# A change to a kernel

A Trainium2 kernel in raw Bass for eight cores. Each change is traced through the code before it is run; then its result is given, and at the end why.

## The inputs

From the reference program:

~~~python
kernel_name = 'mk_seq_postln_d1_jaxref_1024_a810b8'
def setup_inputs(seed: int = 0):
    np.random.seed(seed)
    _w = jnp.asarray
    def _L0_attn_setup():
        import jax, jax.numpy as jnp
        import numpy as np
        D_MODEL = 1024
        NUM_HEADS = 16
        B, S = (1, 4096)
        key = jax.random.key(seed)
        kx, kq, kk, kv, ko = jax.random.split(key, 5)
        std = (1.0 / D_MODEL) ** 0.5
        def trunc(k):
            return std * jax.random.truncated_normal(k, -3.0, 3.0, (D_MODEL, D_MODEL), dtype=jnp.float32)
        return {'x': jax.random.normal(kx, (B, S, D_MODEL), dtype=jnp.float32), 'W_Q': trunc(kq), 'W_K': trunc(kk), 'W_V': trunc(kv), 'W_O': trunc(ko)}
    _L0_attn_in = _L0_attn_setup()
    def _L0_ffn_setup():
        import jax, jax.numpy as jnp
        import numpy as np
        DIM = 1024
        HID = 2816
        E = 8
        TOP_K = 2
        EPS = 1e-06
        def _rmsnorm(x, w):
            var = jnp.mean(jnp.square(x), axis=-1, keepdims=True)
            return x * jax.lax.rsqrt(var + EPS) * w
        key = jax.random.key(seed)
        ks = jax.random.split(key, 5)
        x = jax.random.normal(ks[0], (4, 2048, DIM), dtype=jnp.float32)
        norm_weight = jnp.ones((DIM,), dtype=jnp.float32)
        router_weight = jax.random.normal(ks[1], (E, DIM), dtype=jnp.float32) * 0.02
        gate_up_weight = jax.random.normal(ks[2], (E, 2 * HID, DIM), dtype=jnp.float32) * (0.02 / np.sqrt(E))
        down_weight = jax.random.normal(ks[3], (E, DIM, HID), dtype=jnp.float32) * (0.02 / np.sqrt(E))
        residual_alpha = jnp.float32(1.0)
        return {'x': x, 'norm_weight': norm_weight, 'router_weight': router_weight, 'gate_up_weight': gate_up_weight, 'down_weight': down_weight, 'residual_alpha': residual_alpha}
    _L0_ffn_in = _L0_ffn_setup()
    _d = {
        "L0_attn_x": _L0_attn_in["x"],
        "L0_attn_W_Q": _L0_attn_in["W_Q"],
        "L0_attn_W_K": _L0_attn_in["W_K"],
        "L0_attn_W_V": _L0_attn_in["W_V"],
        "L0_attn_W_O": _L0_attn_in["W_O"],
        "L0_ffn_norm_weight": _L0_ffn_in["norm_weight"],
        "L0_ffn_router_weight": _L0_ffn_in["router_weight"],
        "L0_ffn_gate_up_weight": _L0_ffn_in["gate_up_weight"],
        "L0_ffn_down_weight": _L0_ffn_in["down_weight"],
        "L0_ffn_residual_alpha": _L0_ffn_in["residual_alpha"],
    }
    _x0 = _d["L0_attn_x"]
    _d["L0_attn_x"] = jax.random.normal(jax.random.fold_in(jax.random.key(seed), 1), (4, 4096, 1024), dtype=_x0.dtype)
    del _x0
    return _d
~~~

## The kernel

This version passes the check below. Parts that the changes do not touch are left out, as marked.

~~~python
import numpy as np
import concourse.bass as bass
import concourse.mybir as mybir
from concourse.bass_utils import run_bass_kernel_spmd
F32 = mybir.dt.float32
BF16 = mybir.dt.bfloat16
I32 = mybir.dt.int32
AF = mybir.ActivationFunctionType
ALU = mybir.AluOpType
AX = mybir.AxisListType
D = 1024
S = 4096
B = 4
HID = 2816
E = 8
TOK = 2048
HC = HID // 128
NT = TOK // 128
# ... lines 19 to 23 left out
STEPS = [(s, k, p) for s in range(4) for k, p in enumerate(steps_of(s))]
NST = len(STEPS)
S0 = [sum(len(steps_of(x)) for x in range(s)) for s in range(5)]
NPAIR = 8
# ... lines 28 to 31 left out
LAST_TILES = [[], [0, 1], [2, 3, 4, 5], [6, 7, 8, 9, 10, 11]]
PARTS = {"K": 4, "Q": 4, "V": 4, "W": 4}
def tile_units(tt):
    out = [("W", 0, 2 * tt), ("T", 0, 2 * (tt - 2)), ("W", 0, 2 * tt + 1), ("T", 0, 2 * (tt - 2) + 1), ("L", 0, tt - 3)]
# ... lines 36 to 42 stand in the diff
            out.append((w[0], j + 1, 8 * (j % 2) + int(w[1:]) if w[0] == "V" else int(w[1:])))
    return out
def plan():
    at = [[] for _ in range(NPAIR * NST)]
    for j in range(NPAIR):
        for s in range(4):
            parts = [(u, q) for u in slot_units(j, s) for q in range(PARTS.get(u[0], 1))]
            steps = list(range(3 if j < NPAIR - 1 else 5, S0[s + 1] - S0[s]))
            for x, p in enumerate(parts):
                at[j * NST + S0[s] + steps[x * len(steps) // len(parts)]].append(p)
    return at
UNITS_AT = plan()
# ... lines 55 to 67 stand in the diff
        out.append(("K", 0, hw))
        if hw % 2 == 0:
            out.append(("Q", 0, hw // 2))
        out += [("V", 0, 2 * hw), ("V", 0, 2 * hw + 1), ("R", 0, hw)]
        if hw % 2 == 0:
            out.append(("R", 0, 8 + hw // 2))
    return out + [("B", 0, 0)]
UNO = {}
UEND = []
for u_ in first_units():
    UNO[u_] = len(UNO)
NFIRST = len(UNO)
for j_ in range(NPAIR):
    for s_, k_, _ in STEPS:
        for u_ in ended_at(j_ * NST + S0[s_] + k_):
            UNO[u_] = len(UNO)
# ... lines 84 to 90 stand in the diff
ROWNO = {u: i for i, u in enumerate(ROWS)}
def token_index(half):
    return np.concatenate([np.arange(128) + 128 * (8 * w + 2 * i + half) for w in range(4) for i in range(4)])
NBIG, NSML = 8, 7
ORDER = [0] + [t for i in range(NSML) for t in (i + 1, NBIG + i)]
# ... lines 96 to 109 stand in the diff
    xo = nc.dram_tensor("xo", [TOK, D], F32, kind="ExternalInput").ap()
    wqk = nc.dram_tensor("wqk", [8 * 128, 2 * D], F32, kind="ExternalInput").ap()
    wv = nc.dram_tensor("wv", [4 * 128, 8 * 256], F32, kind="ExternalInput").ap()
    wo = nc.dram_tensor("wo", [128, 8 * D], F32, kind="ExternalInput").ap()
    am = nc.dram_tensor("am", [128, 256], F32, kind="ExternalInput").ap()
    rtt = nc.dram_tensor("rtt", [128, 8 * E], F32, kind="ExternalInput").ap()
    nwt = nc.dram_tensor("nwt", [128, 8], F32, kind="ExternalInput").ap()
    idn = nc.dram_tensor("idn", [128, 128], F32, kind="ExternalInput").ap()
    blk = nc.dram_tensor("blk", [128, 2], F32, kind="ExternalInput").ap()
    nwb = nc.dram_tensor("nwb", [128, D], F32, kind="ExternalInput").ap()
    alb = nc.dram_tensor("alb", [128, 1], F32, kind="ExternalInput").ap()
    wgu = nc.dram_tensor("wgu", [E * HID, 2 * D], F32, kind="ExternalInput").ap()
    wdn = nc.dram_tensor("wdn", [E * HID, D], F32, kind="ExternalInput").ap()
# ... lines 123 to 129 stand in the diff
    out = nc.dram_tensor("out", [TOK, D], F32, kind="ExternalOutput").ap()
    cur = [(nc.sbuf_base + 63) // 64 * 64]
    def place(name, shape, dt):
        off = (cur[0] + 63) // 64 * 64
        cur[0] = off + int(np.prod(shape[1:])) * (2 if dt == BF16 else 4)
        assert cur[0] <= nc.sbuf_top, name
        return nc.alloc_sbuf_tensor_at(name, shape, dt, offset=off).ap()
    def place_at(name, shape, dt, off):
        assert off + int(np.prod(shape[1:])) * (2 if dt == BF16 else 4) <= nc.sbuf_top, name
        return nc.alloc_sbuf_tensor_at(name, shape, dt, offset=off).ap()
    smalls = place("smalls", [128, 8], F32)
    stat = place("stat", [128, 10 * NT], F32)
    lgs = place("lgs", [128, NT * E], F32)
    cs = place("cs", [128, NCST], F32)
    trib = place("trib", [128, 256], BF16)
# ... lines 145 to 150 stand in the diff
    idb = place("idb", [128, 128], BF16)
    widxs = place("widxs", [128, 15 * NSTG], I32)
    zt = place("zt", [128, 256], BF16)
    cw1 = place("cw1", [128, NT], F32)
    cw2 = place("cw2", [128, NT], F32)
# ... lines 156 to 172 left out
    oW = (cur[0] + 63) // 64 * 64
# ... lines 174 to 176 left out
    oL = (cur[0] + 63) // 64 * 64
    num = place("num", [128, 512], F32)
    den = place("den", [128, 512], F32)
    endA = cur[0]
    cur[0] = oY
    wob = place("wob", [128, 8 * D], BF16)
    xh = [place(f"xh{i}", [128, D], F32) for i in range(8)]
    xot = [place(f"xot{i}", [128, D], F32) for i in range(2)]
    nwsb = place("nwsb", [128, D], F32)
# ... lines 186 to 192 stand in the diff
    xt = [place(f"xt{i}", [128, 8 * 512], BF16) for i in range(2)]
    hid = place("hid", [128, HC * 512], BF16)
    oG = (cur[0] + 63) // 64 * 64
    gu = [place(f"gu{i}", [128, 2 * D], BF16) for i in range(RG)]
    wd = [place(f"wd{i}", [128, D], BF16) for i in range(RW)]
# ... lines 198 to 204 stand in the diff
    zb = [place_at(f"zb{i}", [128, D], F32, oG + 4096 * (9 + i)) for i in range(3)]
    sqd = place_at("sqd", [128, D], F32, oG + 4096 * 12)
    outsb = [place_at(f"outsb{i}", [128, D], F32, oG + 4096 * (13 + i)) for i in range(2)]
    sc = [nc.alloc_psum_tensor(f"sc{i}", [128, 1024], F32).ap() for i in range(2)]
    pa = [nc.alloc_psum_tensor(f"pa{i}", [128, 1024], F32).ap() for i in range(2)]
    pb = [t[:, h * 512:(h + 1) * 512] for t in sc + pa for h in range(2)]
# ... lines 211 to 214 left out
    def sem(name):
        return nc.alloc_semaphore(name=name)
    l_x = [sem(f"l_x{i}") for i in range(8)]
# ... lines 218 to 225 left out
    l_al = sem("l_al")
# ... lines 227 to 229 left out
    l_zero = sem("l_zero")
    l_tri = sem("l_tri")
    l_xres = sem("l_xres")
    l_sc = sem("l_sc")
    l_stg = sem("l_stg")
    l_idb = sem("l_idb")
    l_row = [sem(f"l_row{i}") for i in range(4)]
    l_gu = [sem(f"l_gu{i}") for i in range(RG)]
# ... lines 238 to 245 left out
    p_pv = sem("p_pv")
    p_rank = sem("p_rank")
    p_tr = sem("p_tr")
# ... lines 249 to 259 left out
    a_ue = sem("a_ue")
# ... lines 261 to 264 left out
    v_u1 = sem("v_u1")
# ... lines 266 to 274 left out
    v_xh = sem("v_xh")
    v_ntok = sem("v_ntok")
    v_res = sem("v_res")
# ... lines 278 to 283 stand in the diff
    v_ev = sem("v_ev")
    v_z = sem("v_z")
    v_mean = sem("v_mean")
# ... lines 287 to 301 left out
    def tensor_program(e):
# ... lines 303 to 305 left out
        def unit_part(slot, key, q):
# ... lines 307 to 309 left out
            if q == 0:
                if u >= 2:
                    e.wait_ge(v_u1, u - 1)
                if slot >= 1:
                    e.wait_ge(v_num, 2 * slot)
            if kind == "K" or kind == "Q":
                hw = i if kind == "K" else 2 * i
                c0 = D if kind == "K" else 0
                if q == 0:
                    e.wait_ge(l_wqk[j % 2], 16 * (j // 2 + 1))
                    e.wait_ge(l_x[hw], 16)
# ... lines 321 to 323 left out
            elif kind == "V":
                g = j // 2 if j == 0 else (j + 1) // 2
                if q == 0:
                    e.wait_ge(l_wv[g % 2], 16 * (g // 2 + 1))
                    e.wait_ge(l_x[i // 2], 16)
# ... lines 329 to 342 left out
            elif kind == "T":
                tt, half = i // 2, i % 2
                if i == 0:
                    e.wait_ge(l_idn, 16)
                e.wait_ge(v_xh, tt + 1)
# ... lines 348 to 353 stand in the diff
                    m = e.matmul(o[:, 0:E], xhT[i % 2][:, dc * 128:(dc + 1) * 128], wrt[:, dc * E:(dc + 1) * E],
                                 start=(dc == 0), stop=(dc == 7))
            else:
# ... lines 357 to 366 left out
        def scores(n):
# ... lines 368 to 371 left out
            if i == 0:
                e.wait_ge(v_u1, max(UNO[("K", j, 7)], UNO[("Q", j, 3)]) + 1)
# ... lines 374 to 379 left out
        def values(n):
# ... lines 381 to 386 left out
            if k == 0:
                e.wait_ge(v_u1, UEND[slot - 1] if slot > 0 else NFIRST)
# ... lines 389 to 396 left out
            m.then_inc(p_pv, 1)
        e.wait_ge(v_const, 1)
        for key in first_units():
            unit(-1, key)
        scores(0)
        for n in range(NQK):
# ... lines 403 to 406 left out
            for key, q in UNITS_AT[n]:
                unit_part(4 * j + s, key, q)
            if n > 0:
                values(n - 1)
# ... lines 411 to 422 stand in the diff
                e.wait_ge(v_xt, r)
# ... lines 424 to 430 stand in the diff
        dn = 0
        for i, (base, n) in enumerate(TILES):
            x = xt[i % 2]
            e.wait_ge(v_xt, ROWS0[i + 1])
            for hc in range(HC):
                g = HC * i + hc
                e.wait_ge(l_gu[g % RG], 16 * (g // RG + 1))
# ... lines 438 to 464 left out
    def scalar_program(e):
        def bound(j):
# ... lines 467 to 470 left out
            e.activation(b[:, 2:3], b[:, 1:2], AF.Exp, scale=0.5).then_inc(a_bd, 1)
        def denominator(slot):
# ... lines 473 to 475 left out
            e.activation(den[:, :], den[:, :], AF.Exp, scale=-1.0).then_inc(a_rl, 1)
        def moments(tt):
            e.wait_ge(v_z1, tt + 1)
            if tt >= 1:
                e.wait_ge(a_ssq, tt)
            e.activation(sqd1[:, :], xh[tt % 8][:, :], AF.Square, bias=col(nmean, tt), accum_out=col(ssq, tt)).then_inc(a_ssq, 1)
            e.wait_ge(a_ssq, tt + 1)
            e.activation(col(lnv, tt), col(ssq, tt), AF.Ln, scale=1.0 / D, bias=smalls[:, 0:1]).then_inc(a_lnv, 1)
            e.wait_ge(a_lnv, 2 * tt + 1)
            e.activation(col(rstd, tt), col(lnv, tt), AF.Exp, scale=-0.5).then_inc(a_rstd, 1)
        def normed_moments(tt):
            e.wait_ge(v_var, tt + 1)
# ... lines 488 to 493 stand in the diff
            s, k, parts = STEPS[i]
            w = sum(p[2] for p in parts)
            e.wait_ge(p_qk, n + 1)
            if n >= 3:
                e.wait_ge(p_pv, n - 2)
            if i == 0:
                e.wait_ge(v_bound, j + 1)
            e.activation(pt[n % 3].rearrange("p (h q) -> p h q", h=2)[:, :, 0:w],
                         sc[n % 2].rearrange("p (h q) -> p h q", h=2)[:, :, 0:w], AF.Exp, scale=0.125,
                         bias=bnd[j % 2][:, 3:4]).then_inc(a_exp, 1)
            if k == 3 and n > 3:
# ... lines 505 to 510 stand in the diff
                normed_moments(LN_AT[n - 2])
        if NQK in LN_AT:
            moments(LN_AT[NQK])
        denominator(4 * NPAIR - 1)
# ... lines 515 to 526 stand in the diff
                e.wait_ge(p_g, g + 1)
                if g >= 2:
                    e.wait_ge(v_hid, g - 1)
                e.activation(sil[g % 2][:, 0:nn], pb[g % 2][:, 0:nn], AF.Silu).then_inc(a_sil, 1)
        for tt in range(NT):
# ... lines 532 to 534 left out
            e.activation(sqd[:, :], zb[tt % 3][:, :], AF.Square, bias=rs[0][:, 2 * (tt % 3):2 * (tt % 3) + 1],
                         accum_out=rs[1][:, tt % 3:tt % 3 + 1]).then_inc(a_var, 1)
# ... lines 537 to 541 left out
            e.activation(rs[3][:, tt % 3:tt % 3 + 1], rs[2][:, tt % 3:tt % 3 + 1], AF.Exp, scale=-0.5).then_inc(a_rstd, 1)
# ... lines 543 to 545 left out
            e.activation(outsb[tt % 2][:, :], zb[tt % 3][:, :], AF.Identity, scale=rs[3][:, tt % 3:tt % 3 + 1],
                         bias=rs[4][:, tt % 3:tt % 3 + 1]).then_inc(a_out, 1)
    def vector_program(e):
        steps = [0]
        def step(op):
# ... lines 551 to 556 stand in the diff
        e.memset(smalls[:, 2:3], 1e-12)
        e.memset(smalls[:, 3:4], 2.5e-6)
        for i in range(2):
            e.memset(vv[i].rearrange("p (c w) -> p c w", w=192)[:, :, 64:128], 1.0)
        e.memset(zt[:, :], 0.0)
        e.engine_nop().then_inc(v_const, 1)
        def unit(slot, key):
# ... lines 564 to 567 left out
            if kind == "K":
                if j >= 2:
                    e.wait_ge(p_qk, (j - 1) * NST)
                e.tensor_copy(kT[j % 2][:, i * 512:(i + 1) * 512], o[:, :]).then_inc(v_u1, 1)
            elif kind == "Q":
                if j >= 2:
                    e.wait_ge(p_qk, (j - 1) * NST)
                e.tensor_copy(qT[j % 2][:, i * 512:(i + 1) * 512], o[:, :]).then_inc(v_u1, 1)
            elif kind == "V":
                g = j // 2 if j == 0 else (j + 1) // 2
                if g >= 2:
                    e.wait_ge(p_pv, 2 * (g - 1) * NST)
                e.tensor_copy(vv[g % 2][:, 2 * i * 384:(2 * i + 2) * 384].rearrange("p (c a w) -> p c a w", c=4, a=3)[:, :, 0:3:2, :],
                              o.rearrange("p (c a w) -> p c a w", c=4, a=2)).then_inc(v_u1, 1)
            elif kind == "R":
                if i == 0 and j > 0:
                    e.wait_ge(p_u1, UNO[("B", j - 1, 0)] + 1)
                e.tensor_reduce(kqm[:, i:i + 1], o[0:2, :], axis=AX.X, op=ALU.max).then_inc(v_u1, 1)
                if (kind, i) == LAST_ROW[j > 0]:
                    e.wait_ge(v_u1, u + 1)
# ... lines 588 to 590 left out
                    e.tensor_scalar(kqm[:, 14:16], cs[0:2, C_ID2:C_ID2 + 2], kqm[:, 12:13], None, ALU.mult).then_inc(v_dg, 1)
            elif kind == "B":
                if j >= 2:
                    e.wait_ge(a_exp, (j - 1) * NST)
                e.tensor_reduce(bnd[j % 2][:, 0:1], o[:, 0:2], axis=AX.X, op=ALU.max).then_inc(v_u1, 1)
                e.engine_nop().then_inc(v_bm, 1)
            elif kind == "T":
                tt, half = i // 2, i % 2
# ... lines 599 to 604 stand in the diff
            else:
                tt, half = i // 2, i % 2
                if half == 0:
                    e.wait_ge(l_xo[tt % 2], 16 * (tt // 2 + 1))
                    if tt >= 8:
                        e.wait_ge(l_xres, 16 * (tt - 7))
                        e.wait_ge(p_u1, UNO[("T", 0, 2 * (tt - 8) + 1)] + 1)
                e.scalar_tensor_tensor(xh[tt % 8][:, half * 512:half * 512 + 512], o[:, :], 1.0,
                                       xot[tt % 2][:, half * 512:half * 512 + 512], ALU.mult, ALU.add,
                                       accum_out=col(sA if half == 0 else sB, tt)).then_inc(v_u1, 1)
                if half == 1:
# ... lines 616 to 621 stand in the diff
        def sums_out(slot):
            e.wait_ge(p_pv, slot // 4 * NST + S0[slot % 4 + 1])
            e.tensor_copy(den[0:64, :], pa[slot % 2][64:128, 0:512]).then_inc(v_den, 1)
# ... lines 625 to 628 left out
        def weighted(slot):
# ... lines 630 to 632 left out
            e.tensor_tensor(y_sb[:, j * TOK + s * 512:j * TOK + (s + 1) * 512], num[:, :], den[:, :], ALU.mult).then_inc(v_y, 1)
        def normed(tt):
            e.wait_ge(a_rstd, 2 * tt + 1)
            e.tensor_scalar(col(msq, tt), col(ssq, tt), col(rstd, tt), col(rstd, tt), ALU.mult, ALU.mult).then_inc(v_var, 1)
            e.tensor_scalar(xh[tt % 8][:, :], xh[tt % 8][:, :], col(nmean, tt), col(rstd, tt), ALU.add, ALU.mult).then_inc(v_xh, 1)
        def expert_rows(tt):
            e.wait_ge(a_rstd, 2 * tt + 2)
            e.wait_ge(v_xh, tt + 1)
            e.scalar_tensor_tensor(ntok[:, tt * D:(tt + 1) * D], xh[tt % 8][:, :], col(r2s, tt), nwsb[:, :],
                                   ALU.mult, ALU.mult).then_inc(v_ntok, 1)
        e.wait_ge(l_cst, 16)
        for key in first_units():
# ... lines 645 to 647 left out
        for n in range(NQK):
# ... lines 649 to 651 left out
            for x, (c, q0, w, c0) in enumerate(parts):
                if k >= 8 * s:
# ... lines 654 to 656 left out
                    e.tensor_tensor(p3, p3, amb[:, m0:m0 + 128].unsqueeze(1).to_broadcast([128, 2, 128]), ALU.mult).then_inc(v_msk, 1)
# ... lines 658 to 667 left out
            if j == NPAIR - 1 and s == 0 and k == 3:
                e.wait_ge(l_nw, 16)
                e.wait_ge(l_rt, 32)
                for dc in range(8):
                    e.tensor_scalar(wrt[:, dc * E:(dc + 1) * E], wrt[:, dc * E:(dc + 1) * E], nwtb[:, dc:dc + 1], None, ALU.mult)
            if n - 1 in LN_AT:
# ... lines 674 to 679 stand in the diff
            if n + 1 >= NQK:
                normed(LN_AT[n])
        weighted(4 * NPAIR - 1)
        for n in LN_AT:
            if n + 3 >= NQK:
                expert_rows(LN_AT[n])
        for key in TAIL:
# ... lines 687 to 741 stand in the diff
        low = cs[:, C_LOW:C_LOW + 64].rearrange("p (a b) -> p a b", a=E)
        step(e.tensor_scalar(full, cnt, 512.0, None, ALU.is_ge))
        for k in (1024.0, 1536.0, 2048.0):
            step(e.scalar_tensor_tensor(full, cnt, k, full, ALU.is_ge, ALU.add))
        step(e.scalar_tensor_tensor(rem, full, -512.0, cnt, ALU.mult, ALU.add))
        step(e.scalar_tensor_tensor(key, rem, 8.0, cs[:, C_TIE:C_TIE + E], ALU.mult, ALU.add))
        step(e.tensor_tensor(sq8, key.unsqueeze(1).to_broadcast([128, E, E]), key.unsqueeze(2).to_broadcast([128, E, E]), ALU.is_gt))
        step(e.tensor_reduce(tmp, sq8, axis=AX.X, op=ALU.add))
# ... lines 750 to 758 left out
        step(e.tensor_reduce(cum, sq8, axis=AX.X, op=ALU.add))
        tex = rs[11][:, 8:8 + 15]
# ... lines 761 to 767 left out
        step(e.tensor_reduce(cum, sq8, axis=AX.X, op=ALU.add))
        step(e.tensor_tensor(rw[7][:, 64:120].rearrange("p (a b) -> p a b", a=7), cum.unsqueeze(1).to_broadcast([128, 7, E]),
                             cs[:, C_THR:C_THR + 7].unsqueeze(2).to_broadcast([128, 7, E]), ALU.is_le))
        step(e.tensor_reduce(tex[:, 8:15], rw[7][:, 64:120].rearrange("p (a b) -> p a b", a=7), axis=AX.X, op=ALU.add))
        step(e.tensor_scalar(tex[:, 8:15], tex[:, 8:15], 7.0, None, ALU.min))
        step(e.scalar_tensor_tensor(widxs.rearrange("p (a b) -> p a b", a=15), tex.unsqueeze(2).to_broadcast([128, 15, NSTG]), float(NSTG * 128),
# ... lines 774 to 779 stand in the diff
        step(e.tensor_tensor(dif, tmp, key, ALU.subtract))
        slot = rw[7]
        step(e.tensor_tensor(t3(slot), t3(rank), over_t(lim), ALU.is_ge))
        step(e.tensor_tensor(t3(slot), t3(slot), over_t(dif), ALU.mult))
        step(e.tensor_tensor(t3(slot), t3(slot), over_t(key), ALU.add))
# ... lines 785 to 790 left out
        e.tensor_copy(pos2[:, :], rs[1][:, 0:NT]).then_inc(v_pos, 1)
        def turned_out(i, tq):
            n = TILES[i][1]
            e.wait_ge(p_tr, ROWS0[i] + tq + 1)
            if i >= 2:
                e.wait_ge(p_u, HC * (i - 1))
            e.tensor_copy(xt[i % 2][:, 0:8 * n].rearrange("p (c t) -> p c t", c=8)[:, :, tq * 128:(tq + 1) * 128],
                          turned.rearrange("p (c t) -> p c t", c=8)).then_inc(v_xt, 1)
        for tq in range(4):
            turned_out(0, tq)
        dn = 0
        for i, (base, n) in enumerate(TILES):
            for hc in range(HC):
# ... lines 804 to 806 left out
                if i > 0 and hc == 0:
                    e.wait_ge(p_d, 2 * ROWS0[i])
                e.tensor_mul(hid[:, hc * 512:hc * 512 + n], sil[g % 2][:, 0:n], pb[2 + g % 2][:, 0:n]).then_inc(v_hid, 1)
                if i + 1 < len(TILES) and hc in TURN_AT[0:TILES[i + 1][1] // 128]:
                    turned_out(i + 1, TURN_AT.index(hc))
            for tq in range(n // 128):
                for half in range(2):
# ... lines 814 to 817 left out
                    e.tensor_copy(ev[r % NEV][:, half * 512:half * 512 + 512], pb[4 + dn % 3][:, :]).then_inc(v_ev, 1)
                    dn += 1
        def shift(tt):
            k = tt % 3
            e.wait_ge(a_rstd, 2 * NT + tt + 1)
            e.tensor_tensor(rs[4][:, k:k + 1], rs[0][:, 2 * k:2 * k + 1], rs[3][:, k:k + 1], ALU.mult).then_inc(v_rstd, 1)
        for tt in range(NT):
# ... lines 825 to 834 left out
            e.tensor_scalar(rs[0][:, 2 * k:2 * k + 1], rs[5][:, k:k + 1], -1.0 / D, None, ALU.mult).then_inc(v_mean, 1)
# ... lines 836 to 838 left out
    def gpsimd_program(e):
# ... lines 840 to 843 left out
        def load_x(hw):
            e.dma_start(out=xsb[:, hw * 4096:(hw + 1) * 4096], in_=xw[hw * 128:(hw + 1) * 128, :]).then_inc(l_x[hw], 16)
# ... lines 846 to 860 left out
        e.dma_start(out=trib[:, :], in_=tri[:, :]).then_inc(l_tri, 16)
# ... lines 862 to 864 left out
        def square(key):
# ... lines 866 to 868 left out
            e.wait_ge(v_u1, src + 1)
            if r >= 2:
                e.wait_ge(p_u1, UNO[ROWS[r - 2]] + 1)
            t = kT[j % 2][:, i * 512:(i + 1) * 512] if i < 8 else qT[j % 2][:, (i - 8) * 512:(i - 7) * 512]
            e.tensor_tensor(sq[r % 2][:, :], t, t, ALU.mult).then_inc(g_sq, 1)
        for key in ROWS[0:12]:
            square(key)
        staged = 0
        for n in range(NQK):
            j, i = n // NST, n % NST
            s, k, _ = STEPS[i]
            if n == (NPAIR - 1) * NST:
                e.wait_ge(p_u1, UNO[("K", 7, 7)] + 1)
                e.wait_ge(p_u1, UNO[("Q", 7, 3)] + 1)
                e.dma_start(out=wob.rearrange("p (c n) -> p c n", c=8), in_=wo.rearrange("p (c n) -> p c n", c=8)).then_inc(l_wot, 16)
            while staged < min((n + 1) * 2 * E * NSTG // (NQK - 24), 2 * E * NSTG):
                if n > 0:
                    e.wait_ge(p_pv, n)
                stage(staged)
                staged += 1
            for kind, jn, i in ended_at(n):
                if kind == "K" or kind == "Q":
                    square(("R", jn, i if kind == "K" else 8 + i))
                if (kind, i) == ("Q", 3) and jn <= NPAIR - 2:
                    load_wqk(jn + 1)
# ... lines 894 to 899 stand in the diff
            i, hc = g // HC, g % HC
            if hc in STG:
                k = NSTG * ORDER[i] + STG.index(hc)
                return staged, widxs[:, k:k + 1]
            k = HC * ORDER[i] + hc
            return table, widx[:, k:k + 1]
        def load_gu(g):
            if g >= RG:
                e.wait_ge(p_u, g - RG + 1)
            table, rows = rows_of(g, wgu, wgub)
            e.indirect_dma_start(out=gu[g % RG][:, :], out_offset=None, in_=table,
                                 in_offset=bass.IndirectOffsetOnAxis(ap=rows, axis=0)).then_inc(l_gu[g % RG], 16)
        def load_wd(w):
            if w >= RW:
                i = (w - RW) // HC
                e.wait_ge(p_d, 2 * ROWS0[i + 1])
# ... lines 916 to 932 stand in the diff
                w += 1
# ... lines 934 to 939 stand in the diff
            if tt >= 3:
                e.wait_ge(v_z, tt - 2)
            e.indirect_dma_start(out=y1[tt % 3][:, :], out_offset=None, in_=ys,
                                 in_offset=bass.IndirectOffsetOnAxis(ap=pos1[:, tt:tt + 1], axis=0)).then_inc(l_y1[tt % 3], 16)
            e.indirect_dma_start(out=y2[tt % 3][:, :], out_offset=None, in_=ys,
                                 in_offset=bass.IndirectOffsetOnAxis(ap=pos2[:, tt:tt + 1], axis=0)).then_inc(l_y2[tt % 3], 16)
# ... lines 946 to 954 stand in the diff
        e.wait_ge(p_u1, UNO[("K", 7, 7)] + 1)
        e.wait_ge(p_u1, UNO[("Q", 7, 3)] + 1)
        e.dma_start(out=nwsb[:, :], in_=nwb[:, :]).then_inc(l_nw, 16)
        e.dma_start(out=ident[:, :], in_=idn[:, :]).then_inc(l_idn, 16)
        for i in range(2):
            e.dma_start(out=xot[i][:, :], in_=xo[i * 128:(i + 1) * 128, :]).then_inc(l_xo[i], 16)
        for tt in range(NT):
            if tt + 2 < NT:
                e.wait_ge(v_z1, tt + 1)
# ... lines 964 to 983 stand in the diff
                e.dma_start(out=ys[base + tq * 128:base + (tq + 1) * 128, :], in_=ev[r % NEV][:, :]).then_inc(l_ys[r % NEV], 16)
        e.wait_ge(p_u, HC * len(TILES))
        for tt in range(NT + 2):
            if tt < NT:
# ... lines 988 to 1013 left out
def kernel(L0_attn_x, L0_attn_W_Q, L0_attn_W_K, L0_attn_W_V, L0_attn_W_O,
# ... lines 1015 to 1029 left out
    wdn = np.ascontiguousarray(np.asarray(L0_ffn_down_weight, np.float32).transpose(0, 2, 1)).reshape(E * HID, D)
    cst = np.zeros((128, NCST), np.float32)
    cst[:, C_IOTA:C_IOTA + E] = np.arange(E)
    cst[:, C_TIE:C_TIE + E] = np.arange(E)[::-1]
    cst[:, C_THR:C_THR + 8] = np.arange(8)
# ... lines 1035 to 1040 stand in the diff
    in_maps = []
    for c in range(8):
        b, half = c // 2, c % 2
        own = token_index(half)
        order = np.concatenate([own.reshape(4, 512), token_index(1 - half).reshape(4, 512)], axis=1).reshape(8, 512)
# ... lines 1046 to 1057 left out
~~~

## The check

Each version is built for the chip and then run in the instruction-level simulator with its race detector on. The run must end, and the outputs must be finite and agree with the reference within bounds. A version can fail by a data race, a semaphore race, a deadlock, NaN or inf, wrong values, a read of memory that it has not written, or a refusal by the build. The simulator fills memory that was never written with NaN and refuses most reads of bytes that still belong to an earlier tile.

## Change 1, to the kernel above

~~~diff
--- before.py
+++ after.py
@@ -36,7 +36,7 @@
     return [u for u in out if u[2] >= 0]
 def slot_units(j, s):
     if j == NPAIR - 1:
-        return [u for tt in LAST_TILES[s] for u in tile_units(tt)]
+        return [u for tt in LAST_TILES[s] for u in tile_units(tt) + ([("M", 0, 0)] if tt == 8 else [])]
     out = []
     for w in PAIR_UNITS[s].split():
         if w[0] != "V" or j < NPAIR - 2:
@@ -55,13 +55,19 @@
 def ended_at(n):
     return [u for u, q in UNITS_AT[n] if q == PARTS.get(u[0], 1) - 1]
 LN_AT = {n + 1: u[2] // 2 for n in range(NPAIR * NST) for u in ended_at(n) if u[0] == "W" and u[2] % 2 == 1}
+TOP_AT = max(n for n in range(NPAIR * NST) if ("L", 0, 3) in ended_at(n)) + 1
 TAIL = []
 for tt_ in range(12, 16):
     for u_ in tile_units(tt_):
+        if tt_ == 14 and u_[0] == "L":
+            TAIL.append(("A", 0, 1))
         TAIL.append(u_)
         if u_ == ("W", 0, 2 * tt_) and tt_ > 12:
             TAIL.append(("N", 0, tt_ - 1))
-TAIL += [("T", 0, 28), ("N", 0, 15), ("T", 0, 29), ("L", 0, 13), ("T", 0, 30), ("T", 0, 31), ("L", 0, 14), ("L", 0, 15)]
+        if tt_ == 15 and u_ == ("W", 0, 30):
+            TAIL.append(("M", 0, 1))
+TAIL += [("T", 0, 28), ("N", 0, 15), ("T", 0, 29), ("L", 0, 13), ("A", 0, 2), ("T", 0, 30), ("T", 0, 31), ("L", 0, 14), ("M", 0, 2),
+         ("L", 0, 15), ("A", 0, 3), ("M", 0, 3)]
 def first_units():
     out = []
     for hw in range(8):
@@ -84,7 +90,7 @@
         if k_ == S0[s_ + 1] - S0[s_] - 1:
             UEND.append(len(UNO))
 for u_ in TAIL:
-    if u_[0] != "N":
+    if u_[0] not in "NA":
         UNO[u_] = len(UNO)
 NUNIT = len(UNO)
 ROWS = [u for u in UNO if u[0] == "R"]
@@ -96,14 +102,14 @@
 TILES = [(512 * t, 512) if t < NBIG else (512 * NBIG + 256 * (t - NBIG), 256) for t in ORDER]
 SLOTS = 512 * NBIG + 256 * NSML
 ROWS0 = [sum(n // 128 for _, n in TILES[:i]) for i in range(len(TILES) + 1)]
-RG = 18
+RG = 16
 RW = 28
 NEV = 3
 TURN_AT = [6, 10, 14, 18]
 STG = [hc for hc in range(HC) if hc not in (1, 5, 9, 13, 16, 20)]
 NSTG = len(STG)
-C_IOTA, C_TIE, C_THR, C_HC, C_LOW, C_ID2 = 0, 8, 16, 32, 54, 118
-NCST = 120
+C_IOTA, C_TIE, C_THR, C_HC, C_LOW, C_ID2, C_QP = 0, 8, 16, 32, 54, 118, 120
+NCST = 124
 def build_nc():
     nc = bass.Bass("TRN2", target_bir_lowering=False)
     xw = nc.dram_tensor("xw", [8 * 128, 8 * 512], F32, kind="ExternalInput").ap()
@@ -123,7 +129,7 @@
     cst = nc.dram_tensor("cst", [128, NCST], F32, kind="ExternalInput").ap()
     tri = nc.dram_tensor("tri", [128, 256], F32, kind="ExternalInput").ap()
     xres = nc.dram_tensor("xres", [TOK, D], F32, kind="Internal").ap()
-    xs = nc.dram_tensor("xs", [SLOTS, D], BF16, kind="Internal").ap()
+    xs = nc.dram_tensor("xs", [E * TOK, D], BF16, kind="Internal").ap()
     wgub = nc.dram_tensor("wgub", [E * NSTG * 128, 2 * D], BF16, kind="Internal").ap()
     wdnb = nc.dram_tensor("wdnb", [E * NSTG * 128, D], BF16, kind="Internal").ap()
     ys = nc.dram_tensor("ys", [SLOTS, D], F32, kind="Internal").ap()
@@ -145,6 +151,9 @@
     alsb = place("alsb", [128, 1], F32)
     mbf = place("mbf", [128, NT * E], BF16)
     rs = [place(f"rs{i}", [128, 64], F32) for i in range(12)]
+    xpos1 = place("xpos1", [128, NT], I32)
+    xpos2 = place("xpos2", [128, NT], I32)
+    xidx = place("xidx", [128, 46], I32)
     pos1 = place("pos1", [128, NT], I32)
     pos2 = place("pos2", [128, NT], I32)
     widx = place("widx", [128, 15 * HC], I32)
@@ -186,7 +195,7 @@
     ident = place("ident", [128, 128], F32)
     assert cur[0] <= oY + 8 * 4096 * 2
     ntok = place_at("ntok", [128, NT * D], BF16, oK)
-    rw = [place_at(f"rw{i}", [128, NT * E], F32, oL + 512 * i) for i in range(8)]
+    rw = [place_at(f"rw{i}", [128, NT * E], F32, oW + 8192 + 512 * i) for i in range(8)]
     xhT = [place_at(f"xhT{i}", [128, D], F32, oW + 4096 * i) for i in range(2)]
     sqd1 = place_at("sqd1", [128, D], BF16, oW + 16384)
     cur[0] = oY
@@ -198,7 +207,7 @@
     ev = [place(f"ev{i}", [128, D], F32) for i in range(NEV)]
     sil = [place(f"sil{i}", [128, 512], F32) for i in range(2)]
     xrow = [place(f"xrow{i}", [128, D], BF16) for i in range(4)]
-    assert cur[0] <= oL
+    assert cur[0] <= oW + 8192
     y1 = [place_at(f"y1_{i}", [128, D], F32, oG + 4096 * i) for i in range(3)]
     y2 = [place_at(f"y2_{i}", [128, D], F32, oG + 4096 * (3 + i)) for i in range(3)]
     xr = [place_at(f"xr{i}", [128, D], F32, oG + 4096 * (6 + i)) for i in range(3)]
@@ -278,6 +287,8 @@
     v_lg = sem("v_lg")
     v_m = sem("v_m")
     v_idx = sem("v_idx")
+    v_xp = sem("v_xp")
+    v_xi = sem("v_xi")
     v_pos = sem("v_pos")
     v_xt = sem("v_xt")
     v_hid = sem("v_hid")
@@ -348,6 +359,12 @@
                 for b in range(4):
                     m = e.transpose(o[:, b * 128:(b + 1) * 128],
                                     xh[tt % 8][:, half * 512 + b * 128:half * 512 + (b + 1) * 128], ident[:, :])
+            elif kind == "M":
+                if i == 0:
+                    e.wait_ge(l_tri, 16)
+                e.wait_ge(v_m, i + 1)
+                e.matmul(o[:, 0:32], trib[:, 0:128], mbf[:, i * 32:i * 32 + 32], start=True, stop=True)
+                m = e.matmul(o[:, 32:64], trib[:, 128:256], mbf[:, i * 32:i * 32 + 32], start=True, stop=True)
             elif kind == "L":
                 e.wait_ge(v_u1, UNO[("T", 0, 2 * i + 1)] + 1)
                 for dc in range(8):
@@ -411,12 +428,8 @@
         values(NQK - 1)
         e.wait_ge(a_exp, NQK)
         for key in TAIL:
-            if key[0] != "N":
+            if key[0] not in "NA":
                 unit(32, key)
-        e.wait_ge(l_tri, 16)
-        e.wait_ge(v_m, 1)
-        e.matmul(pb[4][:, 0:128], trib[:, 0:128], mbf[:, :], start=True, stop=True).then_inc(p_rank, 1)
-        e.matmul(pb[5][:, 0:128], trib[:, 128:256], mbf[:, :], start=True, stop=True).then_inc(p_rank, 1)
         def turn(r):
             e.wait_ge(l_row[r % 4], 16 * (r // 4 + 1))
             if r > 0:
@@ -424,7 +437,7 @@
             for dc in range(8):
                 m = e.transpose(turned[:, dc * 128:(dc + 1) * 128], xrow[r % 4][:, dc * 128:(dc + 1) * 128], idb[:, :])
             m.then_inc(p_tr, 1)
-        e.wait_ge(v_pos, 1)
+        e.wait_ge(v_u1, NUNIT)
         e.wait_ge(l_idb, 16)
         for r in range(ROWS0[1]):
             turn(r)
@@ -488,6 +501,9 @@
             e.activation(col(lnm, tt), col(msq, tt), AF.Ln, scale=1.0 / D, bias=smalls[:, 1:2]).then_inc(a_lnv, 1)
             e.wait_ge(a_lnv, 2 * tt + 2)
             e.activation(col(r2s, tt), col(lnm, tt), AF.Exp, scale=-0.5).then_inc(a_rstd, 1)
+        def exponentials(g):
+            e.wait_ge(v_lg, g + 1)
+            e.activation(rw[1][:, g * 32:g * 32 + 32], rw[0][:, g * 32:g * 32 + 32], AF.Exp).then_inc(a_ue, 1)
         bound(0)
         for n in range(NQK):
             j, i = n // NST, n % NST
@@ -505,6 +521,8 @@
                 denominator(4 * j + s - 1)
             if (s, k) == (3, 22) and j < NPAIR - 1:
                 bound(j + 1)
+            if n == TOP_AT:
+                exponentials(0)
             if n in LN_AT:
                 moments(LN_AT[n])
             if n - 2 in LN_AT:
@@ -515,12 +533,13 @@
         for n in LN_AT:
             if n + 2 >= NQK:
                 normed_moments(LN_AT[n])
-        for tt in range(12, 16):
-            moments(tt)
-            normed_moments(tt)
+        for key in TAIL:
+            if key[0] == "A":
+                exponentials(key[2])
+            elif key[0] == "W" and key[2] % 2 == 1:
+                moments(key[2] // 2)
+                normed_moments(key[2] // 2)
         n = 2 * NT
-        e.wait_ge(v_lg, 1)
-        e.activation(rw[1][:, :], rw[0][:, :], AF.Exp).then_inc(a_ue, 1)
         for i, (base, nn) in enumerate(TILES):
             for hc in range(HC):
                 g = HC * i + hc
@@ -551,6 +570,12 @@
             steps[0] += 1
             op.then_inc(v_step, 1)
             e.wait_ge(v_step, steps[0])
+        def t3(a):
+            return a.rearrange("p (t e) -> p t e", e=E)
+        iota = cs[:, C_IOTA:C_IOTA + E]
+        rank, mk1, mk2 = rw[0], rw[4], rw[5]
+        cnt = rs[11][:, 40:40 + E]
+        e.memset(rs[11][:, :], 0.0)
         e.memset(ones2[:, :], 1.0)
         e.memset(smalls[:, 0:1], 1e-5)
         e.memset(smalls[:, 1:2], 1e-6)
@@ -599,6 +624,23 @@
                 if tt >= 2:
                     e.wait_ge(p_u1, UNO[("L", 0, tt - 2)] + 1)
                 e.tensor_copy(xhT[tt % 2][:, half * 512:half * 512 + 512], o[:, :]).then_inc(v_u1, 1)
+            elif kind == "M":
+                for t in range(4):
+                    e.tensor_tensor(rank[:, (4 * i + t) * E:(4 * i + t + 1) * E], o[:, t * E:(t + 1) * E], cnt, ALU.add)
+                    m = e.tensor_tensor(cnt, cnt, o[:, 32 + t * E:32 + (t + 1) * E], ALU.add)
+                    if t < 3:
+                        step(m)
+                m.then_inc(v_u1, 1)
+                e.wait_ge(v_u1, u + 1)
+                a = slice(32 * i, 32 * i + 32)
+                step(e.scalar_tensor_tensor(t3(rw[7][:, a]), iota.unsqueeze(1).to_broadcast([128, 4, E]), float(TOK), t3(rank[:, a]),
+                                            ALU.mult, ALU.add))
+                step(e.tensor_tensor(rw[1][:, a], rw[7][:, a], rw[4][:, a], ALU.mult))
+                step(e.tensor_tensor(rw[2][:, a], rw[7][:, a], rw[5][:, a], ALU.mult))
+                step(e.tensor_reduce(rs[6][:, 4 * i:4 * i + 4], t3(rw[1][:, a]), axis=AX.X, op=ALU.add))
+                step(e.tensor_reduce(rs[7][:, 4 * i:4 * i + 4], t3(rw[2][:, a]), axis=AX.X, op=ALU.add))
+                step(e.tensor_copy(xpos1[:, 4 * i:4 * i + 4], rs[6][:, 4 * i:4 * i + 4]))
+                e.tensor_copy(xpos2[:, 4 * i:4 * i + 4], rs[7][:, 4 * i:4 * i + 4]).then_inc(v_xp, 1)
             elif kind == "L":
                 e.wait_ge(a_rstd, 2 * i + 2)
                 e.tensor_scalar(lgs[:, i * E:(i + 1) * E], o[:, 0:E], col(r2s, i), None, ALU.mult).then_inc(v_u1, 1)
@@ -616,6 +658,29 @@
                     e.wait_ge(v_u1, u + 1)
                     step(e.tensor_scalar(col(nmean, tt), col(sA, tt), col(sB, tt), -1.0 / D, ALU.add, ALU.mult))
                     e.engine_nop().then_inc(v_z1, 1)
+        def top_two(g):
+            def over4(a):
+                return a.unsqueeze(2).to_broadcast([128, 4, E])
+            a, t = slice(32 * g, 32 * g + 32), slice(4 * g, 4 * g + 4)
+            lg, sh, u, eq, cand, mk1, mk2, pp2 = [x[:, a] for x in (lgs, rw[0], rw[1], rw[2], rw[3], rw[4], rw[5], rw[6])]
+            iota4 = iota.unsqueeze(1).to_broadcast([128, 4, E])
+            c = [rs[x][:, t] for x in range(4)]
+            e.wait_ge(v_u1, UNO[("L", 0, 4 * g + 3)] + 1)
+            step(e.tensor_reduce(c[0], t3(lg), axis=AX.X, op=ALU.max))
+            e.tensor_tensor(t3(sh), t3(lg), over4(c[0]), ALU.subtract).then_inc(v_lg, 1)
+            e.wait_ge(a_ue, g + 1)
+            step(e.tensor_reduce(c[0], t3(u), axis=AX.X, op=ALU.max))
+            step(e.tensor_tensor(t3(eq), t3(u), over4(c[0]), ALU.is_equal))
+            step(e.scalar_tensor_tensor(t3(cand), t3(eq), -1000.0, iota4, ALU.mult, ALU.add))
+            step(e.tensor_reduce(c[1], t3(cand), axis=AX.X, op=ALU.min))
+            step(e.tensor_tensor(t3(mk1), t3(cand), over4(c[1]), ALU.is_equal))
+            step(e.scalar_tensor_tensor(pp2, mk1, -2.0, u, ALU.mult, ALU.add))
+            step(e.tensor_reduce(c[2], t3(pp2), axis=AX.X, op=ALU.max))
+            step(e.tensor_tensor(t3(eq), t3(pp2), over4(c[2]), ALU.is_equal))
+            step(e.scalar_tensor_tensor(t3(cand), t3(eq), -1000.0, iota4, ALU.mult, ALU.add))
+            step(e.tensor_reduce(c[3], t3(cand), axis=AX.X, op=ALU.min))
+            step(e.tensor_tensor(t3(mk2), t3(cand), over4(c[3]), ALU.is_equal))
+            e.tensor_tensor(mbf[:, a], mk1, mk2, ALU.add).then_inc(v_m, 1)
         def minus_bound(j):
             e.wait_ge(a_bd, j + 1)
             e.tensor_scalar(bnd[j % 2][:, 3:4], bnd[j % 2][:, 2:3], -0.125, SHIFT, ALU.mult, ALU.add).then_inc(v_bound, 1)
@@ -674,6 +739,8 @@
                 normed(LN_AT[n - 1])
             if n - 3 in LN_AT:
                 expert_rows(LN_AT[n - 3])
+            if n == TOP_AT:
+                top_two(0)
         sums_out(4 * NPAIR - 1)
         values_out(4 * NPAIR - 1)
         for n in LN_AT:
@@ -687,55 +754,17 @@
             if key[0] == "N":
                 normed(key[2])
                 expert_rows(key[2])
+            elif key[0] == "A":
+                top_two(key[2])
             else:
                 unit(32, key)
         e.wait_ge(v_u1, NUNIT)
-        e.wait_ge(l_al, 16)
-        step(e.tensor_scalar(alsb[:, :], alsb[:, :], -0.5, 2.0, ALU.max, ALU.min))
-        step(e.tensor_scalar_mul(alsb[:, :], alsb[:, :], 0.5))
-        def t3(a):
-            return a.rearrange("p (t e) -> p t e", e=E)
         def over_e(a):
             return a.unsqueeze(2).to_broadcast([128, NT, E])
         def over_t(a):
             return a.unsqueeze(1).to_broadcast([128, NT, E])
-        iota = cs[:, C_IOTA:C_IOTA + E]
-        c16 = [rs[i][:, 0:NT] for i in range(8)]
-        step(e.tensor_reduce(c16[0], t3(lgs), axis=AX.X, op=ALU.max))
-        e.tensor_tensor(t3(rw[0]), t3(lgs), over_e(c16[0]), ALU.subtract).then_inc(v_lg, 1)
-        u, eq, cand, mk1, mk2, pp2 = rw[1], rw[2], rw[3], rw[4], rw[5], rw[6]
-        e.wait_ge(a_ue, 1)
-        step(e.tensor_reduce(c16[0], t3(u), axis=AX.X, op=ALU.max))
-        step(e.tensor_tensor(t3(eq), t3(u), over_e(c16[0]), ALU.is_equal))
-        step(e.scalar_tensor_tensor(t3(cand), t3(eq), -1000.0, over_t(iota), ALU.mult, ALU.add))
-        step(e.tensor_reduce(c16[1], t3(cand), axis=AX.X, op=ALU.min))
-        step(e.tensor_tensor(t3(mk1), t3(cand), over_e(c16[1]), ALU.is_equal))
-        step(e.scalar_tensor_tensor(pp2[:, :], mk1[:, :], -2.0, u[:, :], ALU.mult, ALU.add))
-        step(e.tensor_reduce(c16[2], t3(pp2), axis=AX.X, op=ALU.max))
-        step(e.tensor_tensor(t3(eq), t3(pp2), over_e(c16[2]), ALU.is_equal))
-        step(e.scalar_tensor_tensor(t3(cand), t3(eq), -1000.0, over_t(iota), ALU.mult, ALU.add))
-        step(e.tensor_reduce(c16[3], t3(cand), axis=AX.X, op=ALU.min))
-        step(e.tensor_tensor(t3(mk2), t3(cand), over_e(c16[3]), ALU.is_equal))
-        e.tensor_tensor(mbf[:, :], mk1[:, :], mk2[:, :], ALU.add).then_inc(v_m, 1)
-        step(e.tensor_tensor(c16[4], c16[0], c16[2], ALU.add))
-        step(e.reciprocal(c16[5], c16[4]))
-        step(e.tensor_scalar(c16[5], c16[5], alsb[:, 0:1], None, ALU.mult))
-        step(e.tensor_tensor(cw1[:, :], c16[0], c16[5], ALU.mult))
-        step(e.tensor_tensor(cw2[:, :], c16[2], c16[5], ALU.mult))
-        rank, tot, sa, sb = rw[0], rw[2], rw[3], rw[6]
-        e.wait_ge(p_rank, 2)
-        step(e.tensor_copy(rank[:, :], pb[4][:, 0:128]))
-        step(e.tensor_copy(tot[:, :], pb[5][:, 0:128]))
-        cur_, nxt = tot, sa
-        for d in (1, 2, 4, 8):
-            e.tensor_copy(nxt[:, 0:d * E], cur_[:, 0:d * E])
-            step(e.tensor_tensor(nxt[:, d * E:], cur_[:, d * E:], cur_[:, 0:(NT - d) * E], ALU.add))
-            cur_, nxt = nxt, (sb if nxt is sa else sa)
-        step(e.tensor_tensor(rank[:, :], rank[:, :], cur_[:, :], ALU.add))
-        step(e.tensor_tensor(rank[:, :], rank[:, :], tot[:, :], ALU.subtract))
-        cnt = cur_[:, (NT - 1) * E:NT * E]
         def s8(i):
-            return rs[i][:, 0:E]
+            return rs[i][:, 16:16 + E]
         full, rem, key, tmp, give, cf, sm, cum = [s8(i) for i in range(8)]
         lim, dif = s8(8), s8(9)
         sq8 = rs[10][:, 0:64].rearrange("p (a b) -> p a b", a=E)
@@ -774,6 +803,46 @@
                                     cs[:, C_HC:C_HC + NSTG].unsqueeze(1).to_broadcast([128, 15, NSTG]), ALU.mult, ALU.add))
         e.scalar_tensor_tensor(widx.rearrange("p (a b) -> p a b", a=15), tex.unsqueeze(2).to_broadcast([128, 15, HC]), float(HID),
                                cs[:, C_HC:C_HC + HC].unsqueeze(1).to_broadcast([128, 15, HC]), ALU.mult, ALU.add).then_inc(v_idx, 1)
+        tb, ts = tex[:, 0:8], tex[:, 8:15]
+        one = rw[7][:, 0:120].rearrange("p (a b) -> p a b", a=15)
+        sel = rw[1][:, 0:120].rearrange("p (a b) -> p a b", a=15)
+        fst, hi, rb = rs[8][:, 24:39], rs[9][:, 24:39], rs[9][:, 40:55]
+        step(e.tensor_tensor(sel[:, 0:8, :], tmp.unsqueeze(1).to_broadcast([128, 8, E]),
+                             cs[:, C_THR:C_THR + 8].unsqueeze(2).to_broadcast([128, 8, E]), ALU.is_le))
+        step(e.tensor_tensor(sel[:, 0:8, :], sel[:, 0:8, :], tmp.unsqueeze(1).to_broadcast([128, 8, E]), ALU.mult))
+        step(e.tensor_tensor(tmp, cum, sm, ALU.subtract))
+        step(e.tensor_tensor(sel[:, 8:15, :], tmp.unsqueeze(1).to_broadcast([128, 7, E]),
+                             cs[:, C_THR:C_THR + 7].unsqueeze(2).to_broadcast([128, 7, E]), ALU.is_le))
+        step(e.tensor_tensor(sel[:, 8:15, :], sel[:, 8:15, :], tmp.unsqueeze(1).to_broadcast([128, 7, E]), ALU.mult))
+        step(e.tensor_reduce(fst, sel, axis=AX.X, op=ALU.max))
+        step(e.tensor_tensor(one, tex.unsqueeze(2).to_broadcast([128, 15, E]), iota.unsqueeze(1).to_broadcast([128, 15, E]), ALU.is_equal))
+        step(e.tensor_tensor(sel, one, cnt.unsqueeze(1).to_broadcast([128, 15, E]), ALU.mult))
+        step(e.tensor_reduce(hi, sel, axis=AX.X, op=ALU.add))
+        step(e.tensor_scalar(hi, hi, -1.0, 0.0, ALU.add, ALU.max))
+        step(e.scalar_tensor_tensor(hi, tex, float(TOK), hi, ALU.mult, ALU.add))
+        step(e.tensor_tensor(sel[:, 8:15, :], one[:, 8:15, :], lim.unsqueeze(1).to_broadcast([128, 7, E]), ALU.mult))
+        step(e.tensor_reduce(rb[:, 8:15], sel[:, 8:15, :], axis=AX.X, op=ALU.add))
+        step(e.tensor_tensor(fst[:, 0:8], cs[:, C_THR:C_THR + 8], fst[:, 0:8], ALU.subtract))
+        step(e.tensor_tensor(fst[:, 8:15], cs[:, C_THR:C_THR + 7], fst[:, 8:15], ALU.subtract))
+        step(e.tensor_scalar(rb[:, 0:8], fst[:, 0:8], 512.0, None, ALU.mult))
+        step(e.scalar_tensor_tensor(rb[:, 8:15], fst[:, 8:15], 256.0, rb[:, 8:15], ALU.mult, ALU.add))
+        step(e.scalar_tensor_tensor(rb, tex, float(TOK), rb, ALU.mult, ALU.add))
+        rows = rw[2][:, 0:46]
+        for t0, nt, nq in ((0, 8, 4), (8, 7, 2)):
+            x3 = rows[:, 4 * t0:4 * t0 + nt * nq].rearrange("p (a b) -> p a b", a=nt)
+            step(e.tensor_tensor(x3, rb[:, t0:t0 + nt].unsqueeze(2).to_broadcast([128, nt, nq]),
+                                 cs[:, C_QP:C_QP + nq].unsqueeze(1).to_broadcast([128, nt, nq]), ALU.add))
+            step(e.tensor_tensor(x3, x3, hi[:, t0:t0 + nt].unsqueeze(2).to_broadcast([128, nt, nq]), ALU.min))
+        e.tensor_copy(xidx[:, :], rows).then_inc(v_xi, 1)
+        c16 = [rs[i][:, 0:NT] for i in range(8)]
+        step(e.tensor_tensor(c16[4], c16[0], c16[2], ALU.add))
+        step(e.reciprocal(c16[5], c16[4]))
+        e.wait_ge(l_al, 16)
+        step(e.tensor_scalar(alsb[:, :], alsb[:, :], -0.5, 2.0, ALU.max, ALU.min))
+        step(e.tensor_scalar_mul(alsb[:, :], alsb[:, :], 0.5))
+        step(e.tensor_scalar(c16[5], c16[5], alsb[:, 0:1], None, ALU.mult))
+        step(e.tensor_tensor(cw1[:, :], c16[0], c16[5], ALU.mult))
+        step(e.tensor_tensor(cw2[:, :], c16[2], c16[5], ALU.mult))
         step(e.tensor_tensor(tmp, cum, sm, ALU.subtract))
         step(e.tensor_scalar(tmp, tmp, 256.0, 512.0 * NBIG, ALU.mult, ALU.add))
         step(e.tensor_tensor(tmp, tmp, lim, ALU.subtract))
@@ -894,6 +963,13 @@
                     if jn % 2 == 0 and jn + 2 <= 6:
                         e.wait_ge(p_u1, UNO[("V", jn - 2, 15)] + 1)
                         load_wv(jn // 2 + 1)
+        e.wait_ge(l_zero, 16)
+        for tt in range(NT):
+            if tt % 4 == 0:
+                e.wait_ge(v_xp, tt // 4 + 1)
+            for xpos in (xpos1, xpos2):
+                e.indirect_dma_start(out=xs, out_offset=bass.IndirectOffsetOnAxis(ap=xpos[:, tt:tt + 1], axis=0),
+                                     in_=ntok[:, tt * D:(tt + 1) * D], in_offset=None).then_inc(l_sc, 16)
         e.wait_ge(v_idx, 1)
         e.wait_ge(l_xres, 16 * NT)
         def rows_of(g, table, staged):
@@ -916,17 +992,24 @@
             table, rows = rows_of(w, wdn, wdnb)
             e.indirect_dma_start(out=wd[w % RW][:, :], out_offset=None, in_=table,
                                  in_offset=bass.IndirectOffsetOnAxis(ap=rows, axis=0)).then_inc(l_wd[w % RW], 16)
-        e.wait_ge(v_pos, 1)
-        e.wait_ge(l_zero, 16)
-        for tt in range(NT):
-            for pos in (pos1, pos2):
-                e.indirect_dma_start(out=xs, out_offset=bass.IndirectOffsetOnAxis(ap=pos[:, tt:tt + 1], axis=0),
-                                     in_=ntok[:, tt * D:(tt + 1) * D], in_offset=None).then_inc(l_sc, 16)
-        e.wait_ge(l_sc, 16 * 2 * NT)
+        def load_rows(i):
+            for tq in range(TILES[i][1] // 128):
+                r = ROWS0[i] + tq
+                if r >= 4:
+                    e.wait_ge(p_tr, r - 3)
+                k = (4 * ORDER[i] if ORDER[i] < NBIG else 4 * NBIG + 2 * (ORDER[i] - NBIG)) + tq
+                e.indirect_dma_start(out=xrow[r % 4][:, :], out_offset=None, in_=xs,
+                                     in_offset=bass.IndirectOffsetOnAxis(ap=xidx[:, k:k + 1], axis=0)).then_inc(l_row[r % 4], 16)
         e.wait_ge(l_stg, 16 * 2 * E * NSTG)
         NG = HC * len(TILES)
         w = 0
         for g in range(NG):
+            if g == 4:
+                e.wait_ge(l_sc, 16 * 2 * NT)
+                e.wait_ge(v_xi, 1)
+                load_rows(0)
+            if g % HC == 16 and g // HC + 1 < len(TILES):
+                load_rows(g // HC + 1)
             load_gu(g)
             while w < NG and w <= g - HC // 2:
                 load_wd(w)
@@ -934,6 +1017,7 @@
         while w < NG:
             load_wd(w)
             w += 1
+        e.wait_ge(v_pos, 1)
         for k in range(NEV):
             e.wait_ge(l_ys[k], 16 * len(range(k, ROWS0[-1], NEV)))
         for tt in range(NT):
@@ -946,9 +1030,8 @@
     def sync_program(e):
         e.dma_start(out=cs[:, :], in_=cst[:, :]).then_inc(l_cst, 16)
         e.wait_ge(v_const, 1)
-        e.wait_ge(l_x[7], 16)
-        e.dma_start(out=xs.rearrange("(p r) (a b) -> p (r a) b", p=128, b=256),
-                    in_=zt.unsqueeze(1).to_broadcast([128, SLOTS // 128 * 4, 256])).then_inc(l_zero, 16)
+        e.dma_start(out=xs.rearrange("(e r) (a b) -> e r a b", e=E, b=256)[:, 0, :, :],
+                    in_=zt[0:E, :].unsqueeze(1).to_broadcast([E, 4, 256])).then_inc(l_zero, 16)
         e.dma_start(out=alsb[:, :], in_=alb[:, :]).then_inc(l_al, 16)
         e.dma_start(out=wrt[:, :], in_=rtt[:, :]).then_inc(l_rt, 16)
         e.dma_start(out=nwtb[:, :], in_=nwt[:, :]).then_inc(l_rt, 16)
@@ -964,20 +1047,7 @@
                 e.dma_start(out=xot[tt % 2][:, :], in_=xo[(tt + 2) * 128:(tt + 3) * 128, :]).then_inc(l_xo[tt % 2], 16)
             e.wait_ge(v_xh, tt + 1)
             e.dma_start(out=xres[tt * 128:(tt + 1) * 128, :], in_=xh[tt % 8][:, :]).then_inc(l_xres, 16)
-        def load_rows(i):
-            base, n = TILES[i]
-            for tq in range(n // 128):
-                r = ROWS0[i] + tq
-                if r >= 4:
-                    e.wait_ge(p_tr, r - 3)
-                e.dma_start(out=xrow[r % 4][:, :], in_=xs[base + tq * 128:base + (tq + 1) * 128, :]).then_inc(l_row[r % 4], 16)
-        e.wait_ge(l_sc, 16 * 2 * NT)
-        e.wait_ge(l_xres, 16 * NT)
-        load_rows(0)
-        load_rows(1)
         for i, (base, n) in enumerate(TILES):
-            if i + 2 < len(TILES):
-                load_rows(i + 2)
             for tq in range(n // 128):
                 r = ROWS0[i] + tq
                 e.wait_ge(v_ev, 2 * (r + 1))
@@ -1035,6 +1105,7 @@
     cst[:, C_HC:C_HC + HC] = np.arange(HC) * 128 + np.arange(128)[:, None]
     cst[:, C_LOW:C_LOW + 64] = np.tril(np.ones((E, E))).reshape(1, 64)
     cst[0:2, C_ID2:C_ID2 + 2] = np.eye(2)
+    cst[:, C_QP:C_QP + 4] = np.arange(4) * 128 + np.arange(128)[:, None]
     tri = np.concatenate([np.triu(np.ones((128, 128), np.float32), 1), np.ones((128, 128), np.float32)], axis=1)
     causal = np.triu(np.ones((128, 128), np.float32))
     nc = build_nc()
~~~

### Trace

1. Hunks in order.
- `slot_units`: ("M",0,0) follows tile 8.
- `TOP_AT`, `TAIL`: A1, A2, A3 and M1, M2, M3 added.
- `UNO` skips "N" and "A".
- `RG` 18 to 16; `C_QP` at 120, `NCST` 124.
- `xs` becomes [E*TOK, D] bf16.
- `xpos1`, `xpos2`, `xidx` placed; `rw` moves to oW+8192; the assert limit becomes oW+8192.
- Semaphores `v_xp`, `v_xi`.
- ScalarE: `exponentials(g)` at TOP_AT and in a TAIL loop.
- VectorE: `rs[11]` memset, unit M, `top_two`, new tile index arithmetic into `xidx`.
- GpSimd: scatter by `xpos`, gather `load_rows`.
- Sync: small zero fill of `xs`, its `load_rows` removed.
- Host: `C_QP` constants.

2. M0 and TOP_AT in the main loop. Slot 3 of the last pair holds tiles 6 to 11. Each tile has two W of 4 parts, two T and one L, so 11 parts, and M0 makes 67 in all. L3 is part 10, and M0 is part 33, after L5. Vector finishes L3 at iteration TOP_AT-1, and `top_two(0)` runs at TOP_AT. Does Vector's wait for ScalarE close? ScalarE at TOP_AT reaches `exponentials(0)` after that step's exp and before its own `moments`. It waits `v_lg >= 1`, which Vector posts in `top_two(0)` from logits 0 to 3. Vector's earlier calls in that iteration are `normed(LN_AT[n-1])` and `expert_rows(LN_AT[n-3])`, fed by ScalarE iterations n-1 and earlier. M0 comes later in the part order, and its `e.wait_ge(v_m, i + 1)` needs 1. This handshake closes, given the unit ordering that is printed.

3. M arithmetic. TensorE writes `o[:, 0:32]` and `o[:, 32:64]`, both with `start=True`. The second start clears bits in the bank, not data (the Trainium skill, PSUM page), and neither group accumulates later, so both results stay. Vector reads one PSUM operand, `o`, and one SBUF operand, `cnt`, which is legal. `cnt` is `rs[11][:, 40:48]`, set by `e.memset(rs[11][:, :], 0.0)`. For t = 0, 1, 2 the update passes through `step`; t = 3 posts `v_u1` and is waited for by `e.wait_ge(v_u1, u + 1)`. `rank` for group i overwrites `rw[0]` only after `exponentials(i)` read it, because `top_two` waited on `a_ue`.

4. TAIL written out from the loop:
- tt=12: W24, T20, W25, T21, L9.
- tt=13: W26, N12, T22, W27, T23, L10.
- tt=14: W28, N13, T24, W29, T25, A1, L11.
- tt=15: W30, N14, M1, T26, W31, T27, L12.
- then T28, N15, T29, L13, A2, T30, T31, L14, M2, L15, A3, M3.
Logits are ready for each A: A1 needs L7, A2 needs L11, A3 needs L15. Each M follows its A. On Vector and TensorE alone the order is consistent.

5. ScalarE's walk through the same list. Its loop is `if key[0] == "A": exponentials(key[2])`, then `elif key[0] == "W" and key[2] % 2 == 1:` with `moments(key[2] // 2)` and `normed_moments(key[2] // 2)` together. Its order is therefore: moments 12, normed_moments 12 (W25); moments 13, normed_moments 13 (W27); moments 14, normed_moments 14 (W29); exponentials 1 (A1); moments 15, normed_moments 15 (W31); exponentials 2; exponentials 3. Is every wait fed before Vector itself stops?

6. First trip, tile 12: `normed_moments(12)` waits `e.wait_ge(v_var, tt + 1)`, so 13. `normed` posts `v_var` once per tile; tiles 0 to 11 give 12, and N12 gives the thirteenth. N12 needs `a_rstd` >= 25, which moments(12) posts. Vector reaches N12 after W26 with no ScalarE result of a later tile. It closes. Tile 13 likewise: N13 follows W28 and gives `v_var` = 14.

7. Tile 14: moments(14) waits `v_z1` >= 15, which Vector posts at W29, so it runs. Then normed_moments(14) waits `v_var` >= 15. The fifteenth post is in `normed(14)`, called at N14. N14 stands after W30, and A1 stands before it on Vector.

8. Vector at A1: `top_two(1)` posts `v_lg` to 2 and stops at `e.wait_ge(a_ue, g + 1)`, that is 2. The printed producer of `a_ue` is `exponentials(g)`, one per call. `exponentials(0)` gave 1; `exponentials(1)` comes after normed_moments(14) in ScalarE's program. Each engine has its own instruction stream, synchronised only through semaphores (the Trainium skill, architecture page), so ScalarE does not skip past its wait to reach the Exp.
The cycle: Vector in A1 needs `a_ue` = 2; ScalarE needs `v_var` = 15 first; `v_var` = 15 needs Vector to pass A1 and L11 and reach N14.
Could another call supply `v_var` early? The loops before TAIL call `normed` only with values of LN_AT, and tiles in LN_AT are those whose W units lie in LAST_TILES, 0 to 11. N12 and N13 bring the count to 14, one short. In the removed code the Exp stood after all four normed_moments, and Vector's wait stood after all of TAIL, so there was no such crossing.

9. Remaining places. A2 has no crossing: ScalarE must finish normed_moments(15), needing N15, which precedes A2 on Vector. A3 is after all of these. So A1 alone is misplaced against ScalarE's order.

10. Scatter and gather. GpSimd waits `v_xp` 1 to 4 for `xpos` and `l_zero` before scattering; `expert_rows` precedes each M of its group on Vector. `load_rows` follows `l_sc` = 512 and `v_xi`. The index is clamped with `hi`, which is e*2048 + max(cnt-1, 0), so an empty expert reads row e*2048, the row that the Sync fill zeroes. No read of unwritten rows shows up here.

11. Space. New placements are 64 + 64 + 184 bytes plus padding, while two `gu` slots of 4096 bytes are gone. The assert limit moves to oW+8192, and the lines that set oL relative to oW are left out, so that total cannot be formed. `C_QP + 4` = 124 fits `NCST`.

12. Weighing. The riskier-looking scatter into unfilled `xs` closes by the clamp to `hi`. The crossing of A1 with normed_moments(14) is certain on every schedule, since both waits sit in straight-line programs and the counts are fixed at 14 against 15 and 1 against 2. TensorE then stalls when its units run out of `v_u1`, and GpSimd at `v_xp` = 2. The forecast is a deadlock in the tail, before any output is written.

Verdict before the run: it deadlocks (chance of passing: 3 in 100).

### Result

The version deadlocked.

~~~text
DeadlockException: Deadlock detected!
simulate(): machine quiescent with 5 timeline(s) still parked — deadlock:
  Core 0: DVE waits for ACT, ACT waits for DVE.
  Core 0: DVE is stuck at I-5404 (EventSemaphore, just before kernel.py:672): a_ue (Sem207) is 1 and must be >= 2. ACT I-9377 (Activation, kernel.py:506) would add 1, but comes 5 instructions after I-9372, where ACT is stuck; 2 more instructions would add to it.
  Core 0: ACT is stuck at I-9372 (EventSemaphore, just before kernel.py:501): v_var (Sem221) is 14 and must be >= 15. DVE I-5437 (TensorScalarPtr, kernel.py:701) would add 1, but comes 33 instructions after I-5404, where DVE is stuck; 1 more instruction would add to it.
  Core 0: SP is stuck at I-267 (EventSemaphore, just before kernel.py:1049): v_xh (Sem222) is 14 and must be >= 15. DVE I-5438 (TensorScalarPtr, kernel.py:702) would add 1, but comes 34 instructions after I-5404, where DVE is stuck; 1 more instruction would add to it.
  Core 0: PE is stuck at I-17955 (EventSemaphore, just before kernel.py:366): v_u1 (Sem212) is 332 and must be >= 333. DVE I-5430 (TensorScalarPtr, kernel.py:646) would add 1, but comes 26 instructions after I-5404, where DVE is stuck; 15 more instructions would add to it.
  Core 0: PL is stuck at I-1274 (EventSemaphore, just before kernel.py:971): v_xp (Sem228) is 1 and must be >= 2. DVE I-5467 (TensorCopy, kernel.py:643) would add 1, but comes 63 instructions after I-5404, where DVE is stuck; 2 more instructions would add to it.
~~~

## Trying a fix

Steps 7 and 8 found this fault. DVE, in `top_two(1)`, has `a_ue` 1 and needs 2; ACT, in `normed_moments(14)`, has `v_var` 14 and needs 15. SP at `v_xh`, PE at `v_u1` and PL at `v_xp` only follow. ScalarE should run `normed_moments` at the N entries, after A1.

~~~diff
--- before.py
+++ after.py
@@ -539,5 +539,6 @@
             elif key[0] == "W" and key[2] % 2 == 1:
                 moments(key[2] // 2)
-                normed_moments(key[2] // 2)
+            elif key[0] == "N":
+                normed_moments(key[2])
         n = 2 * NT
         for i, (base, nn) in enumerate(TILES):
~~~

ScalarE's tail becomes moments 14, exponentials 1, normed_moments 14, moments 15, normed_moments 15, exponentials 2 and 3. Vector at A1 has already posted `v_z1` 15 and `v_lg` 2, so `a_ue` reaches 2; N14 then gives `v_var` 15. The order of `a_ssq`, `a_lnv` and `a_rstd` counts is unchanged. No space is added. The remaining risk is in what the deadlock hid: the `xidx` arithmetic, which rests on left-out lines, and the gathers. Chance of passing: 86 in 100.

The patched version passed the check.

The run confirms that the patch cures the fault: it moves one call and adds no wait, and A1, M1 and the early scatter all stay. The patched version was not run on a chip. The forecast's doubt about the `xidx` arithmetic, which rests on left-out lines, did not come true for this check's inputs; routings that they do not produce stay untested. No other printed place needs the same mend.

## Why change 1 failed

The rule is from the code: in two straight-line programs, no wait may stand ahead of the post that frees the other engine from the wait which its own producer stands behind. Before the change no Vector wait for `a_ue` stood inside TAIL, so calling both moment functions at once was harmless.

A chip would hang too: the architecture page of the Trainium skill has each engine run its own instruction stream, synchronised by semaphores.

The trace in hindsight. Steps 7 and 8 decided it, and the message repeats their counts. Step 9 holds as well: A1 alone was crossed, and moving one call was enough.

Step 2 rests in part on the left-out lines around the main-loop calls, and step 8 on `PAIR_UNITS`, which it takes to hold no W unit; the message's count of `v_var` agrees with that. The first result already settles step 2's handshake, since `a_ue` and `v_xp` had each reached 1.

The first run did not get far enough to test step 10's verdict on the gather and on the scatters of tiles 4 to 15, or the arithmetic of M1 to M3. The patched version ran through them and passed, which bears them out for these inputs. Its build also settles the space total that step 11 could not form.

To carry over. When a per-tile loop on one engine is rewritten to follow a shared unit list with new cross-engine handshakes in it, write out both engines' orders and check that no wait's producer stands behind a wait that only a later post of the waiting engine can satisfy, directly or through other engines. A producer may stand behind other waits, as long as those can be met without that later post.
